# A change to a kernel

A Trainium2 kernel in Tile for eight cores. Each change is traced through the code before it is run; then its result is given, and at the end why.

## The inputs

From the reference program:

~~~python
kernel_name = 'mk_hybrid_d1_jaxref_r8_a47c65'
~~~

The reference program's inputs, by name, type and shape, before any split over the cores:

~~~text
L0_attn_a_hidden_states: bfloat16 [2, 512, 256]
L0_attn_a_w_qkv: bfloat16 [768, 256]
L0_attn_a_b_qkv: bfloat16 [768]
L0_attn_a_w_out: bfloat16 [256, 256]
L0_attn_a_b_out: bfloat16 [256]
L0_attn_b_q_kernel: bfloat16 [16, 256, 128]
L0_attn_b_kv_kernel: bfloat16 [2, 8, 256, 128]
L0_attn_b_out_kernel: bfloat16 [16, 128, 256]
L0_attn_b_q_norm_scale: bfloat16 [128]
L0_attn_b_k_norm_scale: bfloat16 [128]
L0_ffn_wg_router: bfloat16 [32, 256]
L0_ffn_w_gate: bfloat16 [32, 256, 176]
L0_ffn_w_up: bfloat16 [32, 256, 176]
L0_ffn_w_down: bfloat16 [32, 176, 256]
L0_ffn_ws_gate: bfloat16 [256, 352]
L0_ffn_ws_up: bfloat16 [256, 352]
L0_ffn_ws_down: bfloat16 [352, 256]
~~~

## The kernel

This version passes the check below. Parts that the changes do not touch are left out, as marked.

~~~python
import ml_dtypes
import numpy as np
import concourse.bass as bass
import concourse.tile as tile
from concourse import mybir
from concourse.libnrt import PhysicalAddress, get_dma_mask_from_physical, logical_to_physical_core_id
F32 = mybir.dt.float32
BF = mybir.dt.bfloat16
ACT = mybir.ActivationFunctionType
ALU = mybir.AluOpType
AX = mybir.AxisListType
GROUPS = [list(range(8))]
NEG = -1.0e30
# ... lines 14 to 17 left out
def _tables():
    frac = np.arange(0, 128, 2, dtype=np.float32) / 128
    ts = (10000.0 ** frac).astype(np.float32)
    ang = np.arange(0, 512, dtype=np.float32)[:, None] / ts[None, :]
    cos, sin = np.cos(ang), np.sin(ang)
    c = np.concatenate([cos, cos], 1).astype(np.float32)
    s = np.concatenate([-sin, sin], 1).astype(np.float32)
    t = np.arange(128)[:, None]
    u = np.arange(128)[None, :]
    own = np.where(u <= t, 0.0, NEG)
    halo = np.where(u > t, 0.0, NEG)
    first = np.full((128, 128), NEG)
    mask = np.stack([np.concatenate([halo if k else first, own], 1) for k in range(4)]).astype(np.float32)
    return c, s, mask
def kernel(tc: tile.TileContext, ins: dict, outs: list) -> None:
    nc = tc.nc
    out = outs[0]
    b16 = ml_dtypes.bfloat16
    x_in = ins["L0_attn_a_hidden_states"]
    cs, sn, mask_np = _tables()
    cst_d = nc.inline_tensor(np.concatenate([np.eye(128), np.triu(np.ones((128, 128)), 1)], 1).astype(b16), name="cst_iu")
    cT_d = nc.inline_tensor(np.ascontiguousarray(np.stack([cs.T, sn.T], 1)), name="cst_T")
    mask_d = nc.inline_tensor(mask_np.astype(b16), name="cst_mask")
    lt_np = (np.arange(8)[None, :] < np.arange(8)[:, None]).astype(b16)
    lt_d = nc.inline_tensor(np.ascontiguousarray(lt_np), name="cst_lt")
    with (
        tc.sbuf_pool(name="w", bufs=1) as W,
        tc.sbuf_pool(name="s", bufs=1) as S,
        tc.sbuf_pool(name="r", bufs=2) as R,
        tc.psum_pool(name="ps", bufs=7) as PS,
        tc.psum_pool(name="py", bufs=1) as PY,
    ):
        def ps32():
            return PS.tile([128, 512], F32, name="pb", tag="pb")
        def ps16():
            return PS.tile([128, 1024], BF, name="pb16", tag="pb")
        def table(name):
            nc.scalar.preload_act_table_set(name)
        EXPLN = "natural_log_exp_and_others"
        xb = W.tile([128, 4, 256], BF, name="xb")
        nc.sync.dma_start(out=xb[:], in_=x_in[0].rearrange("(k p) h -> p k h", p=128))
        cst = W.tile([128, 256], BF, name="cst")
        nc.scalar.dma_start(out=cst[:], in_=cst_d[:, :])
        ident, upper = cst[:, 0:128], cst[:, 128:256]
        wqkv = W.tile([128, 6, 256], BF, name="wqkv")
        qkv_r = ins["L0_attn_a_w_qkv"].rearrange("(k p) h -> p k h", p=128)
        nc.sync.dma_start(out=wqkv[:, 0:4, :], in_=qkv_r[:, 0:4, :])
        v8 = W.tile([8, 128], BF, name="v8")
        nc.scalar.dma_start(out=v8[0:6, :], in_=ins["L0_attn_a_b_qkv"].rearrange("(k p) -> k p", p=128))
        pid = nc.sync.partition_id()
        chunk = pid % 4
        xo = W.tile([128, 256], BF, name="xo")
        nc.sync.dma_start(out=xo[:], in_=x_in[0, bass.ds(chunk * 128, 128), :])
        nc.sync.dma_start(out=wqkv[:, 4:6, :], in_=qkv_r[:, 4:6, :])
        wo_a = W.tile([128, 2, 256], BF, name="wo_a")
        nc.sync.dma_start(out=wo_a[:], in_=ins["L0_attn_a_w_out"].rearrange("(k p) h -> p k h", p=128))
        bo_a = W.tile([1, 256], BF, name="bo_a")
        nc.scalar.dma_start(out=bo_a[:], in_=ins["L0_attn_a_b_out"].rearrange("(o h) -> o h", o=1))
        table(EXPLN)
        qn, kn = ins["L0_attn_b_q_norm_scale"], ins["L0_attn_b_k_norm_scale"]
        n4 = W.tile([4, 128], BF, name="n4")
        for i, v in enumerate((qn, kn)):
            v1 = v.rearrange("(o h) -> o h", o=1)
            nc.gpsimd.dma_start(out=n4[2 * i:2 * i + 1, :], in_=v1)
            nc.gpsimd.dma_start(out=n4[2 * i + 1:2 * i + 2, 0:64], in_=v1[:, 64:128])
            nc.gpsimd.dma_start(out=n4[2 * i + 1:2 * i + 2, 64:128], in_=v1[:, 0:64])
        wgr = W.tile([32, 256], BF, name="wgr")
        nc.sync.dma_start(out=wgr[:], in_=ins["L0_ffn_wg_router"][:, :])
        wsg = W.tile([128, 2, 352], BF, name="wsg")
        nc.sync.dma_start(out=wsg[:], in_=ins["L0_ffn_ws_gate"].rearrange("(p c) f -> p c f", c=2))
        wsu = W.tile([128, 2, 352], BF, name="wsu")
        nc.sync.dma_start(out=wsu[:], in_=ins["L0_ffn_ws_up"].rearrange("(p c) f -> p c f", c=2))
        wsd = W.tile([128, 3, 256], BF, name="wsd")
        nc.sync.dma_start(out=wsd[:, 0:2, :], in_=ins["L0_ffn_ws_down"][0:256, :].rearrange("(k p) d -> p k d", p=128))
        nc.sync.dma_start(out=wsd[0:96, 2, :], in_=ins["L0_ffn_ws_down"][256:352, :])
        ltr = W.tile([1, 8], BF, name="ltr")
        nc.sync.dma_start(out=ltr[:], in_=lt_d[bass.ds(pid, 1), :])
        eps5 = W.tile([128, 1], F32, name="eps5")
        nc.vector.memset(eps5[:], 1e-5)
        eps6 = W.tile([128, 1], F32, name="eps6")
        nc.vector.memset(eps6[:], 1e-6)
        lna = W.tile([128, 1], F32, name="lna")
# ... lines 100 to 105 stand in the diff
            wg.append(W.tile([128, 2, 8, 176], BF, name=f"wg{g}"))
            wu.append(W.tile([128, 2, 8, 176], BF, name=f"wu{g}"))
            wd.append(W.tile([128, 11, 256], BF, name=f"wd{g}"))
        wqk = W.tile([128, 24, 2, 128], BF, name="wqk")
        wqks = W.tile([128, 24, 2, 128], BF, name="wqks")
        wv = W.tile([128, 8, 2, 128], BF, name="wv")
# ... lines 112 to 131 stand in the diff
            nc.vector.bn_aggr(mv, st[:])
        def rstd(o, var_ap, eps, scale=1.0, bias=None):
            l = R.tile(list(o.shape), F32, name="lnv", tag=f"lnv{o.shape[-1]}")
            nc.scalar.activation(l[:], var_ap, ACT.Ln, bias=eps[:], scale=scale)
            if bias is None:
                nc.scalar.activation(o, l[:], ACT.Exp, scale=-0.5)
            else:
                nc.scalar.activation(o, l[:], ACT.Exp, scale=-0.5, bias=bias[:])
        def layernorm_stats(xap):
            mv = R.tile([128, 2], F32, name="mv", tag="mv")
            stats(mv[:], xap)
            rs = R.tile([128, 1], F32, name="rs", tag="rs")
            rstd(rs[:], mv[:, 1:2], eps5)
            return mv, rs
# ... lines 146 to 260 stand in the diff
            xT = F.tile([128, 4, 128], BF, name=f"xTf{tag}")
            p = ps16()
            for c in range(2):
                nc.tensor.transpose(p[:, c * 128:c * 128 + 128], xh[:, 0, c::2], ident)
            nc.vector.tensor_copy(xT[:, 0:2], p[:, 0:256].rearrange("p (k t) -> p k t", k=2))
# ... lines 266 to 275 stand in the diff
                    nc.tensor.matmul(lg[:, 0:32], xT[:, 2 * v + c, :], wgT[:, c, :], start=v + c == 0, stop=v + c == 2)
            lgs = F.tile([128, 32], F32, name=f"lgs{tag}")
            nc.vector.tensor_copy(lgs[:], lg[:, 0:32])
            m8 = F.tile([128, 8], F32, name=f"m8{tag}")
            nc.vector.max(m8[:], lgs[:])
            nm = F.tile([128, 1], F32, name=f"nmr{tag}")
            nc.vector.tensor_scalar_mul(nm[:], m8[:, 0:1], -1.0)
            sel = F.tile([128, 32], BF, name=f"sel{tag}")
            nc.vector.tensor_scalar(sel[:], lgs[:], m8[:, 5:6], None, ALU.is_ge)
            er = F.tile([128, 32], F32, name=f"er{tag}")
# ... lines 286 to 291 stand in the diff
            nc.vector.tensor_copy(cnt[:], p[0:1, 0:32])
            call = F.tile([1, 8, 32], BF, name=f"call{tag}")
            with tc.collective(replica_groups=GROUPS, shared_outs=[call[:]], sems=1) as cc:
                inc = cc.remote_dma_broadcast_einops(call[:], cnt[:], remote_sem=cc.sems[0], repeat="R p f -> S p R f")
                cc.wait_inc(cc.sems[0], inc, acquire=[call[:]])
            ew = F.tile([128, 32], F32, name=f"ew{tag}")
            es = F.tile([128, 1], F32, name=f"es{tag}")
            nc.vector.scalar_tensor_tensor(ew[:], lgs[:], m8[:, 5:6], er[:], ALU.is_ge, ALU.mult, accum_out=es[:])
# ... lines 300 to 367 stand in the diff
            p = ps16()
            for c in range(2):
                nc.tensor.transpose(p[:, c * 128:c * 128 + 128], xl[:, c::2], ident)
            xT = B.tile([128, 2, 128], BF, name="xTb")
            nc.vector.tensor_copy(xT[:], p[:, 0:256].rearrange("p (c t) -> p c t", c=2))
            kvo = B.tile([128, 2, 1024], BF, name="kvo")
            kvh = B.tile([128, 2, 1024], BF, name="kvh")
            qT = B.tile([128, 16, 128], BF, name="qT")
            rq = B.tile([128, 16], F32, name="rq")
            pss = PS.tile([128, 512], F32, name="pss", tag="pb")
            def proj(n4_):
                pa, pr = ps32(), ps32()
                for pt, w in ((pa, wqk), (pr, wqks)):
                    for i in range(4):
                        for c in range(2):
                            nc.tensor.matmul(pt[:, i * 128:i * 128 + 128], w[:, 4 * n4_ + i, c, :], xT[:, c, :], start=c == 0, stop=c == 1)
                sq = Q.tile([128, 512], BF, name="sq", tag="sq")
                nc.scalar.activation(sq[:], pa[:], ACT.Square)
                return pa, pr, sq
            def rope(pa, pr, tab, add_eng, o):
                ta = Q.tile([128, 4, 128], BF, name="ta", tag="ta")
                tb = Q.tile([128, 4, 128], BF, name="tb", tag="tb")
# ... lines 390 to 417 stand in the diff
                    rank = arm.logical % 8
                    dst = rank - rank % 4 + (rank + 1) % 4
                    peer = logical_to_physical_core_id(arm.logical - rank + dst, arm.node_id_4, trn_type="TRN2")
                    pa_ = PhysicalAddress.from_phys(peer)
                    cc.remote_dma(kvh[:], kvo[:], remote_sem=cc.sems[0], pid=pa_.pnc, routing_id=pa_.rid, dma_engine_mask=get_dma_mask_from_physical(arm.pa.phys, peer))
# ... lines 423 to 430 stand in the diff
            nmx = B.tile([128, 16], F32, name="nmx")
# ... lines 432 to 444 stand in the diff
                a, z = 2 * g, 2 * g + 2
                nc.vector.scalar_tensor_tensor(nmx[:, a:z], mxs[:, a:z], -1.0, rq[:, a:z], ALU.mult, ALU.mult)
                for i in range(2):
                    n = 2 * g + i
                    nc.scalar.activation(pb[:, i, :], sm_[:, i, :], ACT.Exp, bias=nmx[:, n:n + 1], scale=rq[:, n:n + 1], accum_out=sms[:, n:n + 1])
                P[g] = pb
            def norm(g):
                a, z = 2 * g, 2 * g + 2
                nc.vector.reciprocal(rcp[:, a:z], sms[:, a:z])
                nc.gpsimd.tensor_tensor(P[g][:], P[g][:], rcp[:, a:z].rearrange("p (i o) -> p i o", o=1).broadcast_to([128, 2, 256]), ALU.mult)
            def flip(g):
                pt = ps16()
                for i in range(2):
# ... lines 458 to 464 stand in the diff
                for t, vv in ((0, kvh), (1, kvo)):
                    nc.tensor.matmul(pe[:, 0:256], vv[:, 1, g * 128:g * 128 + 128], P[g][:, t * 256:t * 256 + 256], start=t == 0, stop=t == 1)
                nc.vector.tensor_copy(encT[:, 2 * g:2 * g + 2, :], pe[:, 0:256].rearrange("p (i t) -> p i t", i=2))
# ... lines 468 to 515 stand in the diff
~~~

## The check

Each version is built for the chip and then run in the instruction-level simulator with its race detector on. The run must end, and the outputs must be finite and agree with the reference within bounds. A version can fail by a data race, a semaphore race, a deadlock, NaN or inf, wrong values, a read of memory that it has not written, or a refusal by the build. The simulator fills memory that was never written with NaN and refuses most reads of bytes that still belong to an earlier tile. Tile gives a tile its slot at its first write; tiles of one tag take their slots in the order in which the code first writes them, while other ready work may be reordered; a deadlock over slots is found when the kernel is built.

## Change 1, to the kernel above

~~~diff
--- before.py
+++ after.py
@@ -100,6 +100,8 @@
         nc.vector.memset(lna[:], float(np.log(ASCALE)))
         ones = W.tile([128, 128], BF, name="ones")
         nc.vector.memset(ones[:], 1.0)
+        wones = W.tile([128, 512], BF, name="wones")
+        nc.vector.memset(wones[:], 1.0)
         wg, wu, wd = [], [], []
         wd_flat = ins["L0_ffn_w_down"].rearrange("e f d -> (e f) d")
         for g in range(4):
@@ -112,20 +114,39 @@
         wob = W.tile([128, 16, 256], BF, name="wob")
         cT = W.tile([128, 2, 128], F32, name="cT")
         mask = W.tile([128, 256], BF, name="mask")
+        cq = W.tile([128, 2, 128], F32, name="cq")
+        ck = W.tile([128, 2, 128], F32, name="ck")
+        wgT = S.tile([128, 2, 32], BF, name="wgT")
+        nsc = S.tile([128, 4], F32, name="nsc")
         def load_ffn(G):
+            staged = []
             for g in range(4):
-                for w, key, eng in ((wg[g], "L0_ffn_w_gate", nc.gpsimd), (wu[g], "L0_ffn_w_up", nc.vector)):
+                for w, key in ((wg[g], "L0_ffn_w_gate"), (wu[g], "L0_ffn_w_up")):
                     st = G.tile([128, 8, 2, 176], BF, name="stg", tag="stg")
                     nc.sync.dma_start(out=st[:], in_=ins[key][8 * g:8 * g + 8].rearrange("e (p c) f -> p e c f", c=2))
-                    eng.tensor_copy(w[:], st[:].rearrange("p e c f -> p c e f"))
+                    if w is wg[g] and g:
+                        nc.gpsimd.tensor_copy(w[:], st[:].rearrange("p e c f -> p c e f"))
+                    else:
+                        nc.vector.tensor_copy(w[:], st[:].rearrange("p e c f -> p c e f"))
+                    yield
                 nc.sync.dma_start(out=wd[g][:], in_=wd_flat[1408 * g:1408 * (g + 1), :].rearrange("(p j) d -> p j d", j=11))
             kv = ins["L0_attn_b_kv_kernel"]
             nc.sync.dma_start(out=wqk[:, 16:24], in_=kv[0].rearrange("n (p c) h -> p n c h", c=2))
-            nc.sync.dma_start(out=wv[:], in_=kv[1].rearrange("n (p c) h -> p n c h", c=2))
-            nc.sync.dma_start(out=wqk[:, 0:16], in_=ins["L0_attn_b_q_kernel"].rearrange("n (p c) h -> p n c h", c=2))
             nc.sync.dma_start(out=cT[:], in_=cT_d[:, :, bass.ds(chunk * 128, 128)])
             nc.sync.dma_start(out=mask[:], in_=mask_d[bass.ds(chunk, 1), :, :].rearrange("o p f -> (o p) f"))
+            nc.sync.dma_start(out=wqk[:, 0:16], in_=ins["L0_attn_b_q_kernel"].rearrange("n (p c) h -> p n c h", c=2))
+            nc.sync.dma_start(out=wv[:], in_=kv[1].rearrange("n (p c) h -> p n c h", c=2))
             nc.sync.dma_start(out=wob[:], in_=ins["L0_attn_b_out_kernel"].rearrange("n h d -> h n d"))
+            for n0, n1 in ((16, 24), (0, 16)):
+                nc.gpsimd.tensor_copy(wqks[:, n0:n1, :, 0:64], wqk[:, n0:n1, :, 64:128])
+                nc.gpsimd.tensor_copy(wqks[:, n0:n1, :, 64:128], wqk[:, n0:n1, :, 0:64])
+            for i in range(2):
+                nc.gpsimd.tensor_scalar(ck[:, i, :], cT[:, i, :], nsc[:, 2 + i:3 + i], None, ALU.mult)
+                nc.gpsimd.tensor_scalar(cq[:, i, :], cT[:, i, :], nsc[:, i:i + 1], None, ALU.mult)
+        def warm(n, cols=512):
+            p = ps32()
+            for _ in range(n):
+                nc.tensor.matmul(p[:, 0:cols], ones[:], wones[:, 0:cols], start=True, stop=True)
         def stats(mv, xap):
             st = R.tile([128, 6], F32, name="bst", tag="bst")
             nc.vector.bn_stats(st[:], xap)
@@ -146,115 +167,113 @@
         def attention_a(A):
             xln = A.tile([128, 5, 256], BF, name="xln")
             mvo = A.tile([128, 2], F32, name="mvo")
+            mvb = A.tile([128, 4, 2], F32, name="mvb")
+            rso = A.tile([128, 1], F32, name="rso")
+            rsb = A.tile([128, 4], F32, name="rsb")
+            warm(8)
+            Mt = A.tile([128, 2, 256], BF, name="Mt")
+            pm = ps32()
+            for hc in range(2):
+                for oc in range(2):
+                    nc.tensor.matmul(pm[:, hc * 256:hc * 256 + 256], wqkv[:, oc, hc * 128:hc * 128 + 128], wqkv[:, 2 + oc, :], start=oc == 0, stop=oc == 1)
+            p8 = ps16()
+            nc.tensor.transpose(p8[:, 0:6], v8[0:6, :], ident[0:6, 0:6])
+            bqkv = A.tile([128, 6], BF, name="bqkv")
+            nc.scalar.copy(bqkv[:], p8[:, 0:6])
             stats(mvo[:], xo[:])
-            mvb = A.tile([128, 4, 2], F32, name="mvb")
-            for k in range(4):
-                stats(mvb[:, k, :], xb[:, k, :])
-            rso = A.tile([128, 1], F32, name="rso")
             rstd(rso[:], mvo[:, 1:2], eps5)
+            nc.scalar.copy(Mt[:], pm[:].rearrange("p (k h) -> p k h", k=2))
+            stats(mvb[:, 0, :], xb[:, 0, :])
+            stats(mvb[:, 1, :], xb[:, 1, :])
             nc.vector.tensor_scalar(xln[:, 4, :], xo[:], mvo[:, 0:1], rso[:], ALU.subtract, ALU.mult)
-            rsb = A.tile([128, 4], F32, name="rsb")
+            stats(mvb[:, 2, :], xb[:, 2, :])
+            stats(mvb[:, 3, :], xb[:, 3, :])
             rstd(rsb[:], mvb[:, :, 1], eps5)
-            for k in range(4):
-                eng = nc.gpsimd if k == 3 else nc.vector
-                eng.tensor_scalar(xln[:, k, :], xb[:, k, :], mvb[:, k, 0:1], rsb[:, k:k + 1], ALU.subtract, ALU.mult)
+            pb8 = ps32()
+            for hc in range(2):
+                for oc in range(2):
+                    nc.tensor.matmul(pb8[:, hc:hc + 1], wqkv[:, 2 + oc, hc * 128:hc * 128 + 128], bqkv[:, oc:oc + 1], start=oc == 0, stop=oc == 1)
+            bqk = A.tile([128, 2], F32, name="bqk")
+            nc.scalar.copy(bqk[:], pb8[:, 0:2])
+            woT = A.tile([128, 2, 256], BF, name="woT")
+            pw = ps16()
+            for oc in range(2):
+                for k in range(2):
+                    nc.tensor.transpose(pw[:, oc * 256 + k * 128:oc * 256 + k * 128 + 128], wo_a[:, k, oc * 128:oc * 128 + 128], ident)
+            nc.scalar.copy(woT[:], pw[:, 0:512].rearrange("p (k h) -> p k h", k=2))
+            warm(1)
             p = ps16()
             for hc in range(2):
                 nc.tensor.transpose(p[:, hc * 128:hc * 128 + 128], xln[:, 4, hc * 128:hc * 128 + 128], ident)
             xoT = A.tile([128, 2, 128], BF, name="xoT")
             nc.vector.tensor_copy(xoT[:], p[:, 0:256].rearrange("p (k t) -> p k t", k=2))
-            p8 = ps16()
-            nc.tensor.transpose(p8[:, 0:6], v8[0:6, :], ident[0:6, 0:6])
-            bqkv = A.tile([128, 6], BF, name="bqkv")
-            nc.scalar.copy(bqkv[:], p8[:, 0:6])
-            Mt = A.tile([128, 2, 256], BF, name="Mt")
-            p = ps32()
+            for k in range(4):
+                nc.vector.tensor_scalar(xln[:, k, :], xb[:, k, :], mvb[:, k, 0:1], rsb[:, k:k + 1], ALU.subtract, ALU.mult)
+            pq = ps32()
+            for h2 in range(2):
+                for hc in range(2):
+                    nc.tensor.matmul(pq[:, h2 * 128:h2 * 128 + 128], Mt[:, hc, h2 * 128:h2 * 128 + 128], xoT[:, hc, :], start=hc == 0, stop=hc == 1)
+            qm = A.tile([128, 2, 128], BF, name="qm")
+            for h2 in range(2):
+                nc.scalar.activation(qm[:, h2, :], pq[:, h2 * 128:h2 * 128 + 128], ACT.Identity, bias=bqk[:, h2:h2 + 1])
+            Nt = A.tile([128, 2, 256], BF, name="Nt")
+            pn = ps32()
             for hc in range(2):
                 for oc in range(2):
-                    nc.tensor.matmul(p[:, hc * 256:hc * 256 + 256], wqkv[:, oc, hc * 128:hc * 128 + 128], wqkv[:, 2 + oc, :], start=oc == 0, stop=oc == 1)
-            nc.scalar.copy(Mt[:], p[:].rearrange("p (k h) -> p k h", k=2))
-            p = ps32()
-            for hc in range(2):
-                for oc in range(2):
-                    nc.tensor.matmul(p[:, hc:hc + 1], wqkv[:, 2 + oc, hc * 128:hc * 128 + 128], bqkv[:, oc:oc + 1], start=oc == 0, stop=oc == 1)
-            bqk = A.tile([128, 2], F32, name="bqk")
-            nc.scalar.copy(bqk[:], p[:, 0:2])
-            p = ps32()
-            for h2 in range(2):
+                    nc.tensor.matmul(pn[:, hc * 256:hc * 256 + 256], wqkv[:, 4 + oc, hc * 128:hc * 128 + 128], woT[:, oc, :], start=oc == 0, stop=oc == 1)
+            xT = A.tile([128, 2, 4, 128], BF, name="xTa")
+            pt = [ps16(), ps16()]
+            for k in range(4):
                 for hc in range(2):
-                    nc.tensor.matmul(p[:, h2 * 128:h2 * 128 + 128], Mt[:, hc, h2 * 128:h2 * 128 + 128], xoT[:, hc, :], start=hc == 0, stop=hc == 1)
-            qm = A.tile([128, 2, 128], BF, name="qm")
-            for h2 in range(2):
-                if h2:
-                    nc.vector.tensor_scalar(qm[:, h2, :], p[:, h2 * 128:h2 * 128 + 128], bqk[:, h2:h2 + 1], None, ALU.add)
-                else:
-                    nc.scalar.activation(qm[:, h2, :], p[:, h2 * 128:h2 * 128 + 128], ACT.Identity, bias=bqk[:, h2:h2 + 1])
-            xT = A.tile([128, 2, 4, 128], BF, name="xTa")
-            for hc in range(2):
-                p = ps16()
-                for k in range(4):
-                    nc.tensor.transpose(p[:, k * 128:k * 128 + 128], xln[:, k, hc * 128:hc * 128 + 128], ident)
-                if hc:
-                    nc.vector.tensor_copy(xT[:, hc], p[:, 0:512].rearrange("p (k t) -> p k t", k=4))
-                else:
-                    nc.scalar.copy(xT[:, hc], p[:, 0:512].rearrange("p (k t) -> p k t", k=4))
+                    nc.tensor.transpose(pt[hc][:, k * 128:k * 128 + 128], xln[:, k, hc * 128:hc * 128 + 128], ident)
+            nc.scalar.copy(xT[:, 0], pt[0][:, 0:512].rearrange("p (k t) -> p k t", k=4))
+            nc.vector.tensor_copy(xT[:, 1], pt[1][:, 0:512].rearrange("p (k t) -> p k t", k=4))
             sc = ps32()
             for hc in range(2):
                 nc.tensor.matmul(sc[:], qm[:, hc, :], xT[:, hc].rearrange("p k t -> p (k t)"), start=hc == 0, stop=hc == 1)
+            nc.scalar.copy(Nt[:], pn[:].rearrange("p (k h) -> p k h", k=2))
             mx = A.tile([128, 1], F32, name="mx")
             nc.vector.reduce_max(mx[:], sc[:], axis=AX.X)
             nm = A.tile([128, 1], F32, name="nm")
             nc.vector.tensor_scalar_mul(nm[:], mx[:], -1.0 / 16)
+            vn = A.tile([128, 4, 256], BF, name="vn")
+            pv = [ps32(), ps32()]
+            for k in range(4):
+                for hc in range(2):
+                    nc.tensor.matmul(pv[k // 2][:, (k % 2) * 256:(k % 2) * 256 + 256], xT[:, hc, k, :], Nt[:, hc, :], start=hc == 0, stop=hc == 1)
+            pc = ps32()
+            for oc in range(2):
+                nc.tensor.matmul(pc[:, 0:256], bqkv[:, 4 + oc:5 + oc].broadcast_to([128, 128]), woT[:, oc, :], start=oc == 0, stop=False)
+            nc.tensor.matmul(pc[:, 0:256], ones[0:1, :], bo_a[:], start=False, stop=True)
             pa = A.tile([128, 512], BF, name="pa")
             sm = A.tile([128, 1], F32, name="sm")
             nc.scalar.activation(pa[:], sc[:], ACT.Exp, bias=nm[:], scale=1.0 / 16, accum_out=sm[:])
-            woT = A.tile([128, 2, 256], BF, name="woT")
+            nc.scalar.copy(vn[:, 2:4, :], pv[1][:].rearrange("p (k h) -> p k h", k=2))
+            nc.vector.tensor_copy(vn[:, 0:2, :], pv[0][:].rearrange("p (k h) -> p k h", k=2))
+            x0 = A.tile([128, 256], F32, name="x0")
+            nc.vector.tensor_tensor(x0[:], xo[:], pc[:, 0:256], ALU.add)
             p = ps16()
-            for oc in range(2):
-                for k in range(2):
-                    nc.tensor.transpose(p[:, oc * 256 + k * 128:oc * 256 + k * 128 + 128], wo_a[:, k, oc * 128:oc * 128 + 128], ident)
-            nc.scalar.copy(woT[:], p[:, 0:512].rearrange("p (k h) -> p k h", k=2))
-            Nt = A.tile([128, 2, 256], BF, name="Nt")
-            p = ps32()
-            for hc in range(2):
-                for oc in range(2):
-                    nc.tensor.matmul(p[:, hc * 256:hc * 256 + 256], wqkv[:, 4 + oc, hc * 128:hc * 128 + 128], woT[:, oc, :], start=oc == 0, stop=oc == 1)
-            nc.scalar.copy(Nt[:], p[:].rearrange("p (k h) -> p k h", k=2))
-            p = ps32()
-            for oc in range(2):
-                nc.tensor.matmul(p[:, 0:256], bqkv[:, 4 + oc:5 + oc].broadcast_to([128, 128]), woT[:, oc, :], start=oc == 0, stop=False)
-            nc.tensor.matmul(p[:, 0:256], ones[0:1, :], bo_a[:], start=False, stop=True)
-            x0 = A.tile([128, 256], F32, name="x0")
-            nc.vector.tensor_tensor(x0[:], xo[:], p[:, 0:256], ALU.add)
-            vn = A.tile([128, 4, 256], BF, name="vn")
-            for k2 in range(2):
-                p = ps32()
-                for i in range(2):
-                    for hc in range(2):
-                        nc.tensor.matmul(p[:, i * 256:i * 256 + 256], xT[:, hc, 2 * k2 + i, :], Nt[:, hc, :], start=hc == 0, stop=hc == 1)
-                nc.scalar.copy(vn[:, 2 * k2:2 * k2 + 2, :], p[:].rearrange("p (k h) -> p k h", k=2))
+            for c in range(2):
+                nc.tensor.transpose(p[:, c * 32:c * 32 + 32], wgr[:, c::2], ident[0:32, 0:32])
+            nc.tensor.transpose(p[:, 64:68], n4[:, :], ident[0:4, 0:4])
+            warm(2)
+            nc.vector.tensor_copy(wgT[:], p[:, 0:64].rearrange("p (c e) -> p c e", c=2))
+            nc.vector.tensor_copy(nsc[:], p[:, 64:68])
             rc = A.tile([128, 1], F32, name="rc")
-            nc.vector.reciprocal(rc[:], sm[:])
             p = ps16()
             for k in range(4):
                 nc.tensor.transpose(p[:, k * 128:k * 128 + 128], pa[:, k * 128:k * 128 + 128], ident)
             paT = A.tile([128, 4, 128], BF, name="paT")
             nc.vector.tensor_copy(paT[:], p[:, 0:512].rearrange("p (k t) -> p k t", k=4))
+            nc.vector.reciprocal(rc[:], sm[:])
             p = ps32()
             for k in range(4):
                 nc.tensor.matmul(p[:, 0:256], paT[:, k, :], vn[:, k, :], start=k == 0, stop=k == 3)
             x1 = S.tile([128, 256], F32, name="x1")
             nc.vector.scalar_tensor_tensor(x1[:], p[:, 0:256], rc[:], x0[:], ALU.mult, ALU.add)
-            p = ps16()
-            for c in range(2):
-                nc.tensor.transpose(p[:, c * 32:c * 32 + 32], wgr[:, c::2], ident[0:32, 0:32])
-            nc.tensor.transpose(p[:, 64:68], n4[:, :], ident[0:4, 0:4])
-            wgT = S.tile([128, 2, 32], BF, name="wgT")
-            nc.vector.tensor_copy(wgT[:], p[:, 0:64].rearrange("p (c e) -> p c e", c=2))
-            nsc = S.tile([128, 4], F32, name="nsc")
-            nc.vector.tensor_copy(nsc[:], p[:, 64:68])
-            return x1, wgT, nsc
-        def ffn(F, x, wgT, tag, last):
+            return x1
+        def ffn(F, x, wgT, tag, last, stage):
+            warm(4)
             mv, rs = layernorm_stats(x[:])
             xh = F.tile([128, 2, 256], BF, name=f"xh{tag}")
             nc.vector.tensor_scalar(xh[:, 0, :], x[:], mv[:, 0:1], rs[:], ALU.subtract, ALU.mult)
@@ -266,10 +285,44 @@
             xn = F.tile([128, 256], F32, name=f"xn{tag}")
             nc.vector.tensor_scalar(xn[:], x[:], mv[:, 0:1], rs[:], ALU.subtract, ALU.mult)
             nc.vector.tensor_tensor(xh[:, 1, :], xn[:], xh[:, 0, :], ALU.subtract)
+            y = PY.tile([128, 256], F32, name="y", tag="y")
+            ys = [y[:, :], None]
+            hs = F.tile([128, 3, 128], BF, name=f"hs{tag}")
+            hh = [F.tile([128, 11, 128], BF, name=f"h{g}_{tag}") for g in range(4)]
+            wb = F.tile([128, 4, 128], BF, name=f"wb{tag}")
+            def block_mm(g, b):
+                js = range(4 * b, min(4 * b + 4, 11))
+                pg, pu = ps32(), ps32()
+                for pt, w in ((pg, wg[g]), (pu, wu[g])):
+                    for i, j in enumerate(js):
+                        for c in range(2):
+                            nc.tensor.matmul(pt[:, i * 128:i * 128 + 128], w[:, c, :, :].rearrange("p e f -> p (e f)")[:, j::11], xT[:, c, :], start=c == 0, stop=c == 1)
+                return g, b, len(js), pg, pu
+            def block_act(g, b, m, pg, pu):
+                n = m * 128
+                sg = R.tile([128, 512], BF, name="sg", tag="sg")
+                nc.scalar.activation(sg[:, 0:n], pg[:, 0:n], ACT.Silu)
+                nc.vector.tensor_tensor(hh[g][:, 4 * b:4 * b + m, :], sg[:, 0:n].rearrange("p (k t) -> p k t", t=128), pu[:, 0:n].rearrange("p (k t) -> p k t", t=128), ALU.mult)
+            def weigh(g, a, z):
+                nc.vector.tensor_tensor(hh[g][:, a:z], hh[g][:, a:z], wb[:, g:g + 1, :].broadcast_to([128, z - a, 128]), ALU.mult)
+            def down(g, lo, hi, js=range(11), first=False, end=False):
+                for j in js:
+                    nc.tensor.matmul((ys[lo // 128][:, 0:hi - lo]), hh[g][:, j, :], wd[g][:, j, lo:hi], start=first and j == 0, stop=end and j == 10)
+            def down_shared(lo, hi, end):
+                for k in range(3):
+                    n = 128 if k < 2 else 96
+                    nc.tensor.matmul(ys[lo // 128][:, 0:hi - lo], hs[0:n, k, :], wsd[0:n, k, lo:hi], start=False, stop=end and k == 2)
+            pg, pu = ps32(), ps32()
+            for k in range(3):
+                n = 128 if k < 2 else 96
+                for pt, w in ((pg, wsg), (pu, wsu)):
+                    for c in range(2):
+                        nc.tensor.matmul(pt[0:n, k * 128:k * 128 + 128], w[:, c, k * 128:k * 128 + n], xT[:, c, :], start=c == 0, stop=c == 1)
             p = ps16()
             for c in range(2):
                 nc.tensor.transpose(p[:, c * 128:c * 128 + 128], xh[:, 1, c::2], ident)
             nc.vector.tensor_copy(xT[:, 2:4], p[:, 0:256].rearrange("p (k t) -> p k t", k=2))
+            warm(1, 256)
             lg = ps32()
             for v in range(2):
                 for c in range(2):
@@ -286,6 +339,7 @@
             zs = F.tile([128, 1], F32, name=f"zs{tag}")
             nc.scalar.activation(er[:], lgs[:], ACT.Exp, bias=nm[:], accum_out=zs[:])
             table("silu_and_others")
+            b0 = block_mm(0, 0)
             p = ps32()
             nc.tensor.matmul(p[0:1, 0:32], ones[:, 0:1], sel[:], start=True, stop=True)
             cnt = F.tile([1, 32], BF, name=f"cnt{tag}")
@@ -300,68 +354,68 @@
             nc.vector.scalar_tensor_tensor(es[:], zs[:], 1e-20, es[:], ALU.mult, ALU.add)
             nc.vector.reciprocal(es[:], es[:])
             nc.vector.tensor_scalar(ew[:], ew[:], es[:], None, ALU.mult)
+            sg = R.tile([128, 512], BF, name="sg", tag="sg")
+            for (n, lo, hi) in ((128, 0, 2), (96, 2, 3)):
+                nc.scalar.activation(sg[0:n, lo * 128:hi * 128], pg[0:n, lo * 128:hi * 128], ACT.Silu)
+                nc.vector.tensor_tensor(hs[0:n, lo:hi, :].rearrange("p k t -> p (k t)"), sg[0:n, lo * 128:hi * 128], pu[0:n, lo * 128:hi * 128], ALU.mult)
+            b1 = block_mm(0, 1)
+            block_act(*b0)
+            b2 = block_mm(0, 2)
+            block_act(*b1)
+            next(stage, None)
+            next(stage, None)
+            b0 = block_mm(1, 0)
+            block_act(*b2)
             pp = ps32()
             nc.tensor.matmul(pp[:, 0:32], upper, sel[:], start=True, stop=False)
             for r in range(8):
                 nc.tensor.matmul(pp[:, 0:32], ltr[0:1, r:r + 1].broadcast_to([1, 128]), call[:, r, :], start=False, stop=r == 7)
             ww = F.tile([128, 32, 16], BF, name=f"ww{tag}")
             nc.vector.scalar_tensor_tensor(ww[:], pp[:, 0:32].rearrange("p (e o) -> p e o", o=1).broadcast_to([128, 32, 16]), float(CAP), ew[:].rearrange("p (e o) -> p e o", o=1).broadcast_to([128, 32, 16]), ALU.is_lt, ALU.mult)
-            wb = F.tile([128, 4, 128], BF, name=f"wb{tag}")
-            p = ps32()
+            b1 = block_mm(1, 1)
+            block_act(*b0)
+            pw = ps32()
             for g in range(4):
-                nc.tensor.matmul(p[:, g * 128:g * 128 + 128], ww[:, 8 * g:8 * g + 8, :].rearrange("p e o -> p (e o)"), ident, start=True, stop=True)
-            nc.vector.tensor_copy(wb[:], p[:].rearrange("p (g t) -> p g t", g=4))
-            y = PY.tile([128, 256], F32, name="y", tag="y")
-            hs = F.tile([128, 3, 128], BF, name=f"hs{tag}")
-            hh = [F.tile([128, 11, 128], BF, name=f"h{g}_{tag}") for g in range(4)]
-            def shared():
-                pg, pu = ps32(), ps32()
-                for k in range(3):
-                    n = 128 if k < 2 else 96
-                    for pt, w in ((pg, wsg), (pu, wsu)):
-                        for c in range(2):
-                            nc.tensor.matmul(pt[0:n, k * 128:k * 128 + 128], w[:, c, k * 128:k * 128 + n], xT[:, c, :], start=c == 0, stop=c == 1)
-                sg = R.tile([128, 512], BF, name="sg", tag="sg")
-                for (n, lo, hi) in ((128, 0, 2), (96, 2, 3)):
-                    nc.scalar.activation(sg[0:n, lo * 128:hi * 128], pg[0:n, lo * 128:hi * 128], ACT.Silu)
-                    nc.vector.tensor_tensor(hs[0:n, lo:hi, :].rearrange("p k t -> p (k t)"), sg[0:n, lo * 128:hi * 128], pu[0:n, lo * 128:hi * 128], ALU.mult)
-            def gateup(g):
-                for j0 in (0, 4, 8):
-                    js = range(j0, min(j0 + 4, 11))
-                    n = len(js) * 128
-                    pg, pu = ps32(), ps32()
-                    for pt, w in ((pg, wg[g]), (pu, wu[g])):
-                        for j in js:
-                            for c in range(2):
-                                nc.tensor.matmul(pt[:, (j - j0) * 128:(j - j0) * 128 + 128], w[:, c, :, :].rearrange("p e f -> p (e f)")[:, j::11], xT[:, c, :], start=c == 0, stop=c == 1)
-                    sg = R.tile([128, 512], BF, name="sg", tag="sg")
-                    nc.scalar.activation(sg[:, 0:n], pg[:, 0:n], ACT.Silu)
-                    nc.vector.tensor_tensor(hh[g][:, j0:j0 + len(js), :], sg[:, 0:n].rearrange("p (k t) -> p k t", t=128), pu[:, 0:n].rearrange("p (k t) -> p k t", t=128), ALU.mult)
-            def weigh(g):
-                nc.vector.tensor_tensor(hh[g][:], hh[g][:], wb[:, g:g + 1, :].broadcast_to([128, 11, 128]), ALU.mult)
-            def down(g, lo, hi, first=False, end=False):
-                for j in range(11):
-                    nc.tensor.matmul(y[:, lo:hi], hh[g][:, j, :], wd[g][:, j, lo:hi], start=first and j == 0, stop=end and j == 10)
-            def down_shared(lo, hi, end):
-                for k in range(3):
-                    n = 128 if k < 2 else 96
-                    nc.tensor.matmul(y[:, lo:hi], hs[0:n, k, :], wsd[0:n, k, lo:hi], start=False, stop=end and k == 2)
+                nc.tensor.matmul(pw[:, g * 128:g * 128 + 128], ww[:, 8 * g:8 * g + 8, :].rearrange("p e o -> p (e o)"), ident, start=True, stop=True)
+            nc.vector.tensor_copy(wb[:], pw[:].rearrange("p (g t) -> p g t", g=4))
+            weigh(0, 0, 11)
+            b2 = block_mm(1, 2)
+            block_act(*b1)
+            next(stage, None)
+            next(stage, None)
             hi = 128 if last else 256
-            shared()
-            for g in range(4):
-                gateup(g)
-                if g:
-                    down(g - 1, 0, hi, first=g == 1)
-                if g == 1:
+            down(0, 0, hi, first=True)
+            block_act(*b2)
+            weigh(1, 0, 11)
+            for g in (2, 3):
+                b0 = block_mm(g, 0)
+                if g == 2:
                     down_shared(0, hi, False)
-                weigh(g)
-            down(3, 0, hi, end=True)
+                b1 = block_mm(g, 1)
+                block_act(*b0)
+                down(g - 1, 0, hi, js=range(0, 6))
+                block_act(*b1)
+                b2 = block_mm(g, 2)
+                if g == 2:
+                    for _ in stage:
+                        pass
+                weigh(g, 0, 8)
+                down(g - 1, 0, hi, js=range(6, 11))
+                block_act(*b2)
+                weigh(g, 8, 11)
             if last:
-                for g in range(4):
-                    down(g, 128, 256, first=g == 0)
+                ys[1] = ps32()[:, 0:128]
+                down(0, 128, 256, first=True)
+                down(3, 0, hi, end=True)
+                down(1, 128, 256)
+                down(2, 128, 256)
+                down(3, 128, 256)
                 down_shared(128, 256, True)
-            return y
+            else:
+                down(3, 0, hi, end=True)
+            return ys
         def attention_b(B, Q, x, nsc):
+            warm(6)
             mv, rs = layernorm_stats(x[:])
             xl = B.tile([128, 256], BF, name="xlb")
             nc.vector.tensor_scalar(xl[:], x[:], mv[:, 0:1], rs[:], ALU.subtract, ALU.mult)
@@ -390,28 +444,35 @@
                 nc.vector.tensor_tensor(ta[:], pa[:].rearrange("p (i t) -> p i t", i=4), tab[:, 0:1, :].broadcast_to([128, 4, 128]), ALU.mult)
                 nc.vector.tensor_tensor(tb[:], pr[:].rearrange("p (i t) -> p i t", i=4), tab[:, 1:2, :].broadcast_to([128, 4, 128]), ALU.mult)
                 add_eng.tensor_tensor(o, ta[:], tb[:], ALU.add)
-            def kproj(hf):
-                pa, pr, sq = proj(4 + hf)
-                p = ps32()
-                nc.tensor.matmul(p[:], ones[:], sq[:], start=True, stop=True)
-                rk = Q.tile([128, 512], F32, name="rk", tag="rk")
-                rstd(rk[:], p[:], eps6, 1.0 / 128)
-                kr = Q.tile([128, 4, 128], BF, name="kr", tag="kr")
-                rope(pa, pr, ck, nc.vector, kr[:])
-                nc.vector.tensor_tensor(kvo[:, 0, 512 * hf:512 * hf + 512], kr[:].rearrange("p i t -> p (i t)"), rk[:], ALU.mult)
-            def qproj(q4):
-                pa, pr, sq = proj(q4)
+            def qrope(q4, pa, pr, sq):
                 for i in range(4):
                     nc.tensor.matmul(pss[:, 4 * q4 + i:4 * q4 + i + 1], sq[:, i * 128:i * 128 + 128], ones[:, 0:1], start=True, stop=True)
                 rope(pa, pr, cq, nc.gpsimd, qT[:, 4 * q4:4 * q4 + 4, :])
-                rstd(rq[:, 4 * q4:4 * q4 + 4], pss[:, 4 * q4:4 * q4 + 4], eps6, 1.0 / 128, bias=lna)
-            kproj(0)
-            kproj(1)
-            for hf in range(2):
-                p = ps32()
-                for c in range(2):
-                    nc.tensor.matmul(p[:].rearrange("p (n h) -> p n h", h=128), xT[:, c, :], wv[:, 4 * hf:4 * hf + 4, c, :], start=c == 0, stop=c == 1)
-                nc.scalar.copy(kvo[:, 1, 512 * hf:512 * hf + 512], p[:])
+            def krms(p):
+                rk = Q.tile([128, 512], F32, name="rk", tag="rk")
+                rstd(rk[:], p[:], eps6, 1.0 / 128)
+                return rk
+            kr = [Q.tile([128, 4, 128], BF, name=f"kr{i}", tag=f"kr{i}") for i in range(2)]
+            k0 = proj(4)
+            k1 = proj(5)
+            rope(*k0[:2], ck, nc.vector, kr[0][:])
+            p0 = ps32()
+            nc.tensor.matmul(p0[:], ones[:], k0[2][:], start=True, stop=True)
+            rk0 = krms(p0)
+            rope(*k1[:2], ck, nc.vector, kr[1][:])
+            pv0 = ps32()
+            for c in range(2):
+                nc.tensor.matmul(pv0[:].rearrange("p (n h) -> p n h", h=128), xT[:, c, :], wv[:, 0:4, c, :], start=c == 0, stop=c == 1)
+            p1 = ps32()
+            nc.tensor.matmul(p1[:], ones[:], k1[2][:], start=True, stop=True)
+            rk1 = krms(p1)
+            pv1 = ps32()
+            for c in range(2):
+                nc.tensor.matmul(pv1[:].rearrange("p (n h) -> p n h", h=128), xT[:, c, :], wv[:, 4:8, c, :], start=c == 0, stop=c == 1)
+            nc.scalar.copy(kvo[:, 1, 0:512], pv0[:])
+            nc.scalar.copy(kvo[:, 1, 512:1024], pv1[:])
+            for hf, rk in ((0, rk0), (1, rk1)):
+                nc.vector.tensor_tensor(kvo[:, 0, 512 * hf:512 * hf + 512], kr[hf][:].rearrange("p i t -> p (i t)"), rk[:], ALU.mult)
             tick = B.tile([1, 8, 32], BF, name="tick")
             with tc.collective(replica_groups=GROUPS, shared_outs=[kvh[:], tick[:]], sems=2) as cc:
                 for arm in tc.SwitchCoreId([mybir.EngineType.Pool], n=256):
@@ -423,8 +484,11 @@
                 inc = cc.remote_dma_broadcast_einops(tick[:], cst[0:1, 0:32], remote_sem=cc.sems[1], repeat="R p f -> S p R f")
                 cc.wait_inc(cc.sems[0], 16, acquire=[kvh[:]])
                 cc.wait_inc(cc.sems[1], inc, acquire=[tick[:]])
-            for q4 in range(4):
-                qproj(q4)
+            q0 = proj(0)
+            q1 = proj(1)
+            qrope(0, *q0)
+            qrope(1, *q1)
+            rstd(rq[:, 0:8], pss[:, 0:8], eps6, 1.0 / 128, bias=lna)
             yb = PY.tile([128, 256], F32, name="yb", tag="y")
             encT = B.tile([128, 16, 128], BF, name="encT")
             mxs = B.tile([128, 16], F32, name="mxs")
@@ -432,13 +496,16 @@
             sms = B.tile([128, 16], F32, name="sms")
             rcp = B.tile([128, 16], F32, name="rcp")
             P = {}
-            def score(g):
+            def score_mm(g):
                 sp = ps32()
-                sm_ = Q.tile([128, 2, 256], F32, name="smk", tag="smk")
-                pb = Q.tile([128, 2, 256], BF, name="pbx", tag="pbx")
                 for i in range(2):
                     for t, kk in ((1, kvo), (0, kvh)):
                         nc.tensor.matmul(sp[:, i * 256 + t * 128:i * 256 + t * 128 + 128], qT[:, 2 * g + i, :], kk[:, 0, g * 128:g * 128 + 128], start=True, stop=True)
+                P[g] = sp
+            def softmax(g):
+                sp = P[g]
+                sm_ = Q.tile([128, 2, 256], F32, name="smk", tag="smk")
+                pb = Q.tile([128, 2, 256], BF, name="pbx", tag="pbx")
                 for i in range(2):
                     n = 2 * g + i
                     nc.vector.tensor_tensor_reduce(sm_[:, i, :], sp[:, i * 256:i * 256 + 256], mask[:], 1.0, NEG, ALU.add, ALU.max, mxs[:, n:n + 1])
@@ -458,7 +525,10 @@
                     for t in range(2):
                         nc.tensor.transpose(pt[:, (2 * t + i) * 128:(2 * t + i) * 128 + 128], P[g][:, i, t * 128:t * 128 + 128], ident)
                 pT = Q.tile([128, 512], BF, name="pT", tag="pT")
-                nc.scalar.copy(pT[:], pt[:, 0:512])
+                if g % 2:
+                    nc.vector.tensor_copy(pT[:], pt[:, 0:512])
+                else:
+                    nc.scalar.copy(pT[:], pt[:, 0:512])
                 P[g] = pT
             def value(g):
                 pe = ps32()
@@ -468,48 +538,51 @@
             def project(g):
                 for n in (2 * g, 2 * g + 1):
                     nc.tensor.matmul(yb[:], encT[:, n, :], wob[:, n, :], start=n == 0, stop=n == 15)
-            E = mybir.EngineType
-            with tc.manual_schedule(engines={E.PE, E.Activation, E.DVE}):
-                for s in range(12):
-                    if s < 8:
-                        score(s)
-                    if 1 <= s < 9:
-                        norm(s - 1)
-                    if 2 <= s < 10:
-                        flip(s - 2)
-                    if 3 <= s < 11:
-                        value(s - 3)
-                    if 4 <= s:
-                        project(s - 4)
+            for s in range(13):
+                if s < 8:
+                    score_mm(s)
+                if 1 <= s < 9:
+                    softmax(s - 1)
+                if s in (1, 2):
+                    qx = proj(s + 1)
+                    qrope(s + 1, *qx)
+                    if s == 2:
+                        rstd(rq[:, 8:16], pss[:, 8:16], eps6, 1.0 / 128, bias=lna)
+                if 2 <= s < 10:
+                    norm(s - 2)
+                if 3 <= s < 11:
+                    flip(s - 3)
+                if 4 <= s < 12:
+                    value(s - 4)
+                if 5 <= s:
+                    project(s - 5)
             return yb
-        with tc.sbuf_pool(name="a", bufs=1) as A, tc.sbuf_pool(name="g", bufs=2) as G:
-            load_ffn(G)
-            x1, wgT, nsc = attention_a(A)
-            for n0, n1 in ((16, 24), (0, 16)):
-                nc.gpsimd.tensor_copy(wqks[:, n0:n1, :, 0:64], wqk[:, n0:n1, :, 64:128])
-                nc.gpsimd.tensor_copy(wqks[:, n0:n1, :, 64:128], wqk[:, n0:n1, :, 0:64])
-            cq = W.tile([128, 2, 128], F32, name="cq")
-            ck = W.tile([128, 2, 128], F32, name="ck")
-            for i in range(2):
-                nc.gpsimd.tensor_scalar(cq[:, i, :], cT[:, i, :], nsc[:, i:i + 1], None, ALU.mult)
-                nc.gpsimd.tensor_scalar(ck[:, i, :], cT[:, i, :], nsc[:, 2 + i:3 + i], None, ALU.mult)
-            with tc.sbuf_pool(name="fa", bufs=1) as F:
-                y = ffn(F, x1, wgT, "A", False)
-                x2 = S.tile([128, 256], F32, name="x2")
-                nc.vector.tensor_tensor(x2[:], x1[:], y[:], ALU.add)
-            table(EXPLN)
-        with tc.sbuf_pool(name="b", bufs=1) as B, tc.sbuf_pool(name="q", bufs=3) as Q:
-            yb = attention_b(B, Q, x2, nsc)
-            x3 = S.tile([128, 256], F32, name="x3")
-            nc.vector.tensor_tensor(x3[:], x2[:], yb[:], ALU.add)
-        with tc.sbuf_pool(name="fb", bufs=1) as F:
-            y = ffn(F, x3, wgT, "B", True)
-            for h in range(2):
-                lo = 128 * h
-                x4 = F.tile([128, 128], BF, name=f"x4{h}")
-                nc.vector.tensor_tensor(x4[:], x3[:, lo:lo + 128], y[:, lo:lo + 128], ALU.add)
-                oall = F.tile([128, 8, 128], BF, name=f"oall{h}")
-                with tc.collective(replica_groups=GROUPS, shared_outs=[oall[:]], sems=1) as cc:
-                    inc = cc.remote_dma_broadcast_einops(oall[:], x4[:], remote_sem=cc.sems[0], repeat="R p f -> S p R f")
-                    cc.wait_inc(cc.sems[0], inc, acquire=[oall[:]])
-                nc.sync.dma_start(out=out.rearrange("b (k p) h -> p (b k) h", p=128)[:, :, lo:lo + 128], in_=oall[:])
+        E = mybir.EngineType
+        with tc.manual_schedule(engines={E.PE, E.Activation, E.DVE}):
+            with tc.sbuf_pool(name="a", bufs=1) as A, tc.sbuf_pool(name="g", bufs=2) as G:
+                stage = load_ffn(G)
+                next(stage)
+                next(stage)
+                x1 = attention_a(A)
+                with tc.sbuf_pool(name="fa", bufs=1) as F:
+                    y = ffn(F, x1, wgT, "A", False, stage)
+                    for _ in stage:
+                        pass
+                    x2 = S.tile([128, 256], F32, name="x2")
+                    nc.vector.tensor_tensor(x2[:], x1[:], y[0], ALU.add)
+                table(EXPLN)
+            with tc.sbuf_pool(name="b", bufs=1) as B, tc.sbuf_pool(name="q", bufs=3) as Q:
+                yb = attention_b(B, Q, x2, nsc)
+                x3 = S.tile([128, 256], F32, name="x3")
+                nc.vector.tensor_tensor(x3[:], x2[:], yb[:], ALU.add)
+            with tc.sbuf_pool(name="fb", bufs=1) as F:
+                y = ffn(F, x3, wgT, "B", True, iter(()))
+                for h in range(2):
+                    lo = 128 * h
+                    x4 = F.tile([128, 128], BF, name=f"x4{h}")
+                    nc.vector.tensor_tensor(x4[:], x3[:, lo:lo + 128], y[h][:, 0:128], ALU.add)
+                    oall = F.tile([128, 8, 128], BF, name=f"oall{h}")
+                    with tc.collective(replica_groups=GROUPS, shared_outs=[oall[:]], sems=1) as cc:
+                        inc = cc.remote_dma_broadcast_einops(oall[:], x4[:], remote_sem=cc.sems[0], repeat="R p f -> S p R f")
+                        cc.wait_inc(cc.sems[0], inc, acquire=[oall[:]])
+                    nc.sync.dma_start(out=out.rearrange("b (k p) h -> p (b k) h", p=128)[:, :, lo:lo + 128], in_=oall[:])
~~~

### Trace

1. Hunks in order.
- Constants: `wones` [128,512] BF is added.
- Loader: `load_ffn` becomes a generator over tag `stg` (two slots). It takes in the `wqks`, `ck` and `cq` work. `wgT` and `nsc` are now created before it. `warm` is added (tag `pb`).
- `attention_a`: reordered, with named PSUM tiles `pm, pb8, pw, pq, pn, pt, pv, pc`.
- `ffn`: split into `block_mm`, `block_act`, a ranged `weigh` and `down`, and `ys`.
- `attention_b`: K and Q projections split, tags `kr0` and `kr1` added, `score` split into `score_mm` and `softmax`, and 13 pipeline trips.
- Driver: one `manual_schedule` over PE, Activation and DVE now wraps everything.

2. Loader trips. Does each weight get written before its first read in code order?
- The two `next(stage)` calls before `attention_a` run wg0 and wu0 up to their yields. The shared and `block_mm(0, ...)` work in `ffn` follows.
- The next pair issues `wd[0]`, wg1 and wu1, just ahead of `b0 = block_mm(1, 0)`.
- The third pair issues `wd[1]`, wg2 and wu2, ahead of `down(0, 0, hi, first=True)` and `block_mm(2, 0)`.
- At g=2, `for _ in stage` issues `wd[2]`, wg3, wu3, `wd[3]` and the attention_b loads. `block_mm(3, ...)`, `down(2)` and `down(3)` come later.

`down(1)` at g=2 needs `wd[1]`, issued in the third pair. No read leads its writer. In the second `ffn` the stage is `iter(())`, and `next(stage, None)` returns quietly.

3. The tail of the generator reads `nsc[:, 2 + i:3 + i]` and `nsc[:, i:i + 1]`. The writer is `nc.vector.tensor_copy(nsc[:], p[:, 64:68])` in `attention_a`, traced before `ffn` drains the stage. `wqks` is copied after both `wqk` DMAs. All these GpSimd operands lie in SBUF, so the rule against PSUM on that engine is kept.

4. Can `stg` deadlock with two slots? The third tile (wg1) waits for the DVE copy of wg0, the first staged copy in DVE order. The fourth waits for wu0's copy, also early. wg2 waits for the GpSimd copy of wg1, and wu2 for the GpSimd copy of wg2 or the DVE copy of wu1, whichever frees a slot first. The GpSimd copy may queue behind the `call` exchange, but that exchange needs only `cnt`, which depends on `sel` and PE work using wg0 and wu0. The chain always points backwards.

5. PSUM slots in `attention_a` (7 of `pb`).
- Early: warm, `pm`, `p8`, `pb8`, `pw`, warm, `p`. Their readers (`bqkv`, `Mt`, `bqk`, `woT`, `xoT`) depend on nothing later on PE.
- Middle: `pn`, `pt[0]`, `pt[1]` and `sc` are live together, since `Nt` is copied after `sc`; that is four.
- Late: `sc`, `pv[0]`, `pv[1]`, `pc`, the router `p` and a warm tile make six. Exp frees `sc` before the `pa` transposes need anything from it.

ACT runs `bqkv`, `rso`, `Mt`, `rsb`. DVE supplies `mvo` first and the `mvb` statistics after `rso` is used. No cycle closes.

6. Arithmetic of the reordered part: `qm` now takes both halves through Identity with `bqk[:, h2:h2 + 1]`, equal to the old add. `pv[k // 2]` columns `(k % 2) * 256` hold k=0,1 and k=2,3, matching `vn[:, 0:2]` and `vn[:, 2:4]`. `x0` takes `pc`, whose group runs start on oc=0 to stop on the `bo_a` row. The router and norm transposes keep their columns 0:64 and 64:68.

7. Slots in `ffn`. Shared `pg, pu` stay live across `p`, warm, `lg`, `b0` (two) and the count `p`. If nothing were freed that would be eight, but the second `p` is read by the `xT[:, 2:4]` copy, `lg` by `lgs`, and warm has no reader. None of those waits on a later PE tile, so the true minimum is five. From then on at most two block pairs are live, plus `pp` or `pw`. The name `pw` belongs to this function and does not clash.

8. Weighting and sums. `weigh(2, 0, 8)` follows `block_act(*b0)` and `block_act(*b1)`, which write j=0..7; `weigh(g, 8, 11)` follows b2, which writes 8..10. `down(1)` splits into 0..5 and 6..10 with no start flag, after `down(0, first=True)`. Shared is added once at g=2. `down(3, end=True)` stops at j=10.

In the last call, does the new second half damage the first accumulation? `ys[1]` is its own `pb` tile, and the Trainium skill on PSUM says a first-matmul clear reaches one bank over the written quadrants. `y` is in pool `py`, another bank, so opening `ys[1]` while `y` lacks `down(3)` leaves it intact. The second half gets groups 0, 1, 2, 3 and shared once each. Output columns are `ys[lo // 128][:, 0:hi - lo]`, and the driver reads `y[h][:, 0:128]`: indices 0 and 1 agree.

9. `attention_b`, K part. PE first writes pa, pr (4), pa, pr (5), `p0`, `pv0`, `p1`, `pv1`: eight against seven. `pv1` therefore waits for pa of `k0`, released by its Square and by `rope(*k0[:2], ...)`, neither of which depends on `pv1`. ACT meets both V copies after `krms(p1)`, and `p1` precedes `pv1` on PE. That closes without a cycle. `kr[0]` and `kr[1]` have separate tags, and `rk0`, `rk1` fit three slots. Both halves of `kvo` are written before the exchange.

10. Q part and pipeline. `pss` gets its slot at `qrope(0)`, beside two projection pairs: five. Single start/stop columns later in that bank clear bits, not data. The `rstd` over 0:8 reads columns written by `qrope(0)` and `qrope(1)`; 8:16 is read at s=2 after `qrope(3)`.
- s=1: `score_mm(1)`, `softmax(0)`, `proj(2)`: `pss`, sp0, sp1 and two more.
- s=2: sp2 and `proj(3)`; with sp0 released by `softmax(0)` the peak is `pss`, sp1, sp2 and four, seven in all. `proj(2)`'s pair is released by a DVE rope placed before `softmax(1)`.
- s=4: `score_mm(4)` needs heads 8 and 9, from `proj(2)`. `score_mm(6)` at s=6 needs heads 12 and 13, from `proj(3)`.
- s=12: only `project(7)`, n=14,15, with stop at 15.

11. Dictionary and buffers. `P[g]` is the score bank at s=g, `pb` after s=g+1, `pT` after `flip` at s=g+3, and `value` reads it at s=g+4. Could `pbx` run short with three slots? At s=g+3 `softmax(g+2)` precedes `flip(g)`: tiles g, g+1 and g+2, exactly three. `softmax(g+3)` comes at s=g+4, after that flip. `ta` and `tb` of `proj(3)` reuse the slot of `q0`, freed by a GpSimd add that needs only earlier DVE work.

12. Engines and space. `flip` on odd g reads bf16 PSUM on VectorE, which the Trainium skill's PSUM page allows. Growth is 1 KiB for `wones` and about 3 KiB for the extra `kr` tag, small beside the roughly 208 KiB usable.

13. The wider `manual_schedule` now holds collectives and `SwitchCoreId`. The switch names only Pool, not one of the three pinned engines. How the builder treats this nesting is not printed, and the Trainium skill does not say.

14. Weighing: no fault was found on any path. The riskiest new access is `ys[1]` accumulating while `y` is still open, closed by `ys[1] = ps32()[:, 0:128]` lying in another bank. The remaining doubt is the enlarged manual order around the collectives. The forecast is a pass.

Verdict before the run: it passes the check (chance of passing: 80 in 100).

### Result

The version passed the check.

## Why change 1 passed

A near version read memory that it had not written, or went out of bounds:

~~~text
concourse.bass_interp.WorkerFailure: Worker process crashed during simulation: 1 (exit code 1), 2 (exit code 1), 3 (exit code 1), 4 (exit code 1), 5 (exit code 1), 6 (exit code 1), 7 (exit code 1), 8 (exit code 1)
Worker 1 raised RuntimeError: Attempt to read data for sbuf tensor wqk_167 (id: 36) accessed memory that's uninitialized
(The other workers' errors are in this exception's `raised`, and on stderr.)
~~~

From that version to this one (the hunks that bear on the fault; 6 others are left out):

~~~diff
--- before.py
+++ after.py
@@ -115,4 +115,8 @@
         cT = W.tile([128, 2, 128], F32, name="cT")
         mask = W.tile([128, 256], BF, name="mask")
+        cq = W.tile([128, 2, 128], F32, name="cq")
+        ck = W.tile([128, 2, 128], F32, name="ck")
+        wgT = S.tile([128, 2, 32], BF, name="wgT")
+        nsc = S.tile([128, 4], F32, name="nsc")
         def load_ffn(G):
             staged = []
@@ -134,5 +138,10 @@
             nc.sync.dma_start(out=wv[:], in_=kv[1].rearrange("n (p c) h -> p n c h", c=2))
             nc.sync.dma_start(out=wob[:], in_=ins["L0_attn_b_out_kernel"].rearrange("n h d -> h n d"))
-            yield
+            for n0, n1 in ((16, 24), (0, 16)):
+                nc.gpsimd.tensor_copy(wqks[:, n0:n1, :, 0:64], wqk[:, n0:n1, :, 64:128])
+                nc.gpsimd.tensor_copy(wqks[:, n0:n1, :, 64:128], wqk[:, n0:n1, :, 0:64])
+            for i in range(2):
+                nc.gpsimd.tensor_scalar(ck[:, i, :], cT[:, i, :], nsc[:, 2 + i:3 + i], None, ALU.mult)
+                nc.gpsimd.tensor_scalar(cq[:, i, :], cT[:, i, :], nsc[:, i:i + 1], None, ALU.mult)
         def warm(n, cols=512):
             p = ps32()
@@ -300,9 +308,9 @@
             def down(g, lo, hi, js=range(11), first=False, end=False):
                 for j in js:
-                    nc.tensor.matmul(y[:, lo:hi], hh[g][:, j, :], wd[g][:, j, lo:hi], start=first and j == 0, stop=end and j == 10)
+                    nc.tensor.matmul((ys[lo // 128][:, 0:hi - lo]), hh[g][:, j, :], wd[g][:, j, lo:hi], start=first and j == 0, stop=end and j == 10)
             def down_shared(lo, hi, end):
                 for k in range(3):
                     n = 128 if k < 2 else 96
-                    nc.tensor.matmul(y[:, lo:hi], hs[0:n, k, :], wsd[0:n, k, lo:hi], start=False, stop=end and k == 2)
+                    nc.tensor.matmul(ys[lo // 128][:, 0:hi - lo], hs[0:n, k, :], wsd[0:n, k, lo:hi], start=False, stop=end and k == 2)
             pg, pu = ps32(), ps32()
             for k in range(3):
@@ -390,6 +398,6 @@
                 b2 = block_mm(g, 2)
                 if g == 2:
-                    next(stage, None)
-                    next(stage, None)
+                    for _ in stage:
+                        pass
                 weigh(g, 0, 8)
                 down(g - 1, 0, hi, js=range(6, 11))
@@ -397,4 +405,5 @@
                 weigh(g, 8, 11)
             if last:
+                ys[1] = ps32()[:, 0:128]
                 down(0, 128, 256, first=True)
                 down(3, 0, hi, end=True)
@@ -555,13 +564,5 @@
                 next(stage)
                 next(stage)
-                x1, wgT, nsc = attention_a(A)
-                for n0, n1 in ((16, 24), (0, 16)):
-                    nc.gpsimd.tensor_copy(wqks[:, n0:n1, :, 0:64], wqk[:, n0:n1, :, 64:128])
-                    nc.gpsimd.tensor_copy(wqks[:, n0:n1, :, 64:128], wqk[:, n0:n1, :, 0:64])
-                cq = W.tile([128, 2, 128], F32, name="cq")
-                ck = W.tile([128, 2, 128], F32, name="ck")
-                for i in range(2):
-                    nc.gpsimd.tensor_scalar(cq[:, i, :], cT[:, i, :], nsc[:, i:i + 1], None, ALU.mult)
-                    nc.gpsimd.tensor_scalar(ck[:, i, :], cT[:, i, :], nsc[:, 2 + i:3 + i], None, ALU.mult)
+                x1 = attention_a(A)
                 with tc.sbuf_pool(name="fa", bufs=1) as F:
                     y = ffn(F, x1, wgT, "A", False, stage)
~~~

The place most likely to break is the lazy loader: each weight DMA must be issued, in traced order, before the first read of its tile. The rule comes from the check and the message: a copy that reads SBUF memory no earlier instruction wrote is refused.

Here `nc.gpsimd.tensor_copy(wqks[:, n0:n1, :, 0:64], wqk[:, n0:n1, :, 64:128])` stands in the generator after both `wqk` DMAs, and `for _ in stage: pass` at g=2 runs that tail before `attention_b`. `nsc` is filled in `attention_a`, before the tail reads it.

The near version made the same copies straight after `attention_a`, when only two `next(stage)` calls had run, so no `wqk` DMA existed; the message names `wqk_167`. The kernel before change 1 was protected because `load_ffn(G)` ran whole first.

At least two more near-version faults are masked (not run). Its two `next(stage, None)` calls at g=2 stop after wu3, so `wd[3]` is issued only after `down(3)` reads it; the full drain cures that. Its second-half start also hit the bank of the open `y`; by the PSUM page a start clears the whole bank's bits, so `down(3)` would overwrite. `ys[1] = ps32()[:, 0:128]` gives another bank.

On a chip. No chip run of this version is shown, and a pass in the simulator leaves that open.

The trace in hindsight. Step 3 decided it, with step 2: the `wqks` copies follow both `wqk` DMAs, and the g=2 drain also issues `wd[3]` before `down(3)`. Step 8 closed the shared-bank risk correctly.

Step 5 is false in two clauses. The first is "the `mvb` statistics after `rso` is used". Slices 0 and 1 are computed before the `xln[:, 4, :]` line that uses `rso`; only slices 2 and 3 come after. All four still precede `rsb`, so its conclusion stands. The second is that `pn`, `pt[0]`, `pt[1]` and `sc` are live together: the first `sc` matmul reads `xT[:, 0]`, already copied out of `pt[0]`, so at most three of them are live at once. Four is an overcount, which does not hurt the argument.

The recounted figures hold: eight tiles against seven in step 9, seven at s=2 in step 10, three `pbx` tiles in step 11. Step 13 left the wide `manual_schedule` around the collectives open; the pass settles that it builds and runs in the simulator.

To carry over. When an upfront loader becomes a generator, count its resumes against every consumer, including loads after the last yield and derived copies traced elsewhere, and check each read follows the resume that issues its DMA.
